# Spatial stage: staging of the depthwise bias for the Gelu activations on the scalar engine

A Trainium2 kernel in raw Bass, reviewed for correctness before it was run.

## The reference

~~~python
import numpy as np
import jax
import jax.numpy as jnp
def _softmax(x, axis=-1):
    return jax.nn.softmax(x, axis=axis)
def _gelu(x):
    return jax.nn.gelu(x, approximate=True)
def _silu(x):
    return jax.nn.silu(x)
def _sigmoid(x):
    return jax.nn.sigmoid(x)
def _layernorm(x, axis=-1, eps=1e-5):
    m = jnp.mean(x, axis=axis, keepdims=True)
    v = jnp.var(x, axis=axis, keepdims=True)
    return (x - m) / jnp.sqrt(v + eps)
def _scatter_add(tgt, idx, src, axis=0):
    return tgt.at[idx].add(src)
def _segment_sum(src, seg, n):
    return jax.ops.segment_sum(src, seg, n)
kernel_name = 'mk_conv_seq_d1_conv_nchw64_848e58'
def setup_inputs(seed: int = 0):
    np.random.seed(seed)
    _w = jnp.asarray
    def _rec_inputs():
        import jax
        import jax.numpy as jnp
        _gk = jax.random.key(seed)
        x = -0.000125 + 0.9999 * jax.random.normal(jax.random.fold_in(_gk, 1), (8, 64, 256, 256), jnp.float32)
        return x
    x = _rec_inputs()
    def _L0_conv_setup():
        import jax, jax.numpy as jnp
        import numpy as np
        from jax import lax
        P = 8
        DN = ('NCHW', 'OIHW', 'NCHW')
        key = jax.random.key(seed)
        ks = jax.random.split(key, 8)
        B, D, H, W = (8, 64, 256, 256)
        C = 4 * D
        return {'x': jax.random.normal(ks[0], (B, D, H, W), jnp.float32), 'w_in': jax.random.normal(ks[1], (C, D, 1, 1), jnp.float32) * 0.05, 'b_in': jax.random.normal(ks[2], (C,), jnp.float32) * 0.05, 'fft_filter': jnp.ones((C, 1, 1, P, P // 2 + 1), jnp.float32), 'w_dw': jax.random.normal(ks[3], (C, 1, 7, 7), jnp.float32) * 0.05, 'b_dw': jax.random.normal(ks[4], (C,), jnp.float32) * 0.05, 'w_out': jax.random.normal(ks[5], (D, C, 1, 1), jnp.float32) * 0.05, 'b_out': jax.random.normal(ks[6], (D,), jnp.float32) * 0.05}
    _L0_conv_all = _L0_conv_setup()
    _L0_conv_in = {k: v for k, v in _L0_conv_all.items() if k in ('w_in', 'b_in', 'fft_filter', 'w_dw', 'b_dw', 'w_out', 'b_out', )}
    del _L0_conv_all
    return {
        "x": x,
        "L0_conv_w_in": _L0_conv_in["w_in"],
        "L0_conv_b_in": _L0_conv_in["b_in"],
        "L0_conv_fft_filter": _L0_conv_in["fft_filter"],
        "L0_conv_w_dw": _L0_conv_in["w_dw"],
        "L0_conv_b_dw": _L0_conv_in["b_dw"],
        "L0_conv_w_out": _L0_conv_in["w_out"],
        "L0_conv_b_out": _L0_conv_in["b_out"],
    }
def reference(x, L0_conv_w_in, L0_conv_b_in, L0_conv_fft_filter, L0_conv_w_dw, L0_conv_b_dw, L0_conv_w_out, L0_conv_b_out):
    import jax
    import jax.numpy as jnp
    def _L0_conv_ref(x, w_in, b_in, fft_filter, w_dw, b_dw, w_out, b_out):
        import jax, jax.numpy as jnp
        import numpy as np
        from jax import lax
        P = 8
        DN = ('NCHW', 'OIHW', 'NCHW')
        B, D, H, W = x.shape
        C = w_in.shape[0]
        x = lax.conv_general_dilated(x, w_in, (1, 1), 'SAME', dimension_numbers=DN)
        x = x + b_in[None, :, None, None]
        xp = x.reshape(B, C, H // P, P, W // P, P).transpose(0, 1, 2, 4, 3, 5)
        xf = jnp.fft.rfft2(xp)
        xf = xf * fft_filter
        xp = jnp.fft.irfft2(xf, s=(P, P))
        x = xp.transpose(0, 1, 2, 4, 3, 5).reshape(B, C, H, W)
        x = lax.conv_general_dilated(x, w_dw, (1, 1), 'SAME', dimension_numbers=DN, feature_group_count=C)
        x = x + b_dw[None, :, None, None]
        x = jax.nn.gelu(x, approximate=False)
        x = lax.conv_general_dilated(x, w_out, (1, 1), 'SAME', dimension_numbers=DN)
        return x + b_out[None, :, None, None]
    def _gn(v, G=32, eps=1e-5):
        B_, C_, H_, W_ = v.shape
        g = v.reshape(B_, G, C_ // G, H_, W_)
        m = jnp.mean(g, axis=(2, 3, 4), keepdims=True)
        s = jnp.var(g, axis=(2, 3, 4), keepdims=True)
        return ((g - m) / jnp.sqrt(s + eps)).reshape(v.shape)
    def _ln_c(v, eps=1e-6):
        m = jnp.mean(v, axis=1, keepdims=True)
        s = jnp.var(v, axis=1, keepdims=True)
        return (v - m) / jnp.sqrt(s + eps)
    def _ln_t(v, eps=1e-5):
        m = jnp.mean(v, axis=-1, keepdims=True)
        s = jnp.var(v, axis=-1, keepdims=True)
        return (v - m) / jnp.sqrt(s + eps)
    def _to_tokens(v):
        B_, C_, H_, W_ = v.shape
        return v.reshape(B_, C_, H_ * W_).transpose(0, 2, 1)
    def _from_tokens(t, like):
        B_, C_, H_, W_ = like.shape
        return t.transpose(0, 2, 1).reshape(B_, C_, H_, W_)
    x = _L0_conv_ref(x, L0_conv_w_in, L0_conv_b_in, L0_conv_fft_filter, L0_conv_w_dw, L0_conv_b_dw, L0_conv_w_out, L0_conv_b_out)
    return x
_drawn_inputs = setup_inputs
def setup_inputs(seed=0):
    import zlib
    import numpy as np
    out = dict(_drawn_inputs(seed))
    spreads = {'L0_conv_fft_filter': (1.0, 0.2)}
    factors = {}
    for name, (base, spread) in spreads.items():
        noise = np.random.default_rng([zlib.crc32(name.encode()), seed]).standard_normal(out[name].shape)
        drawn = base * np.exp(spread * noise) if base else spread * noise
        out[name] = jnp.asarray(drawn.astype(out[name].dtype))
    for name, factor in factors.items():
        out[name] = (out[name] * factor).astype(out[name].dtype)
    return out
~~~

## The kernel before

This version passed the check below.

~~~python
from contextlib import ExitStack
import numpy as np
import concourse.bass as bass
from concourse import mybir
from concourse.alu_op_type import AluOpType as ALU
F32 = mybir.dt.float32
F32R = mybir.dt.float32r
ACT = mybir.ActivationFunctionType
PATCH = 8
TAPS = 7
HALO = TAPS // 2
SPREAD = PATCH + 2 * HALO
BLK_Y, BLK_X = 2 * PATCH, PATCH
PX = BLK_Y * BLK_X
REACH_Y, REACH_X = 2 * BLK_Y, 2 * BLK_X
REACH = REACH_Y * REACH_X
GRP = 4
IMG = 2
BANK = 512
def real(ap):
    return ap.bitcast(F32R)
class Named:
    def __init__(self, nc, ctx, stage):
        self.nc, self.ctx, self.stage = nc, ctx, stage
    def sbuf(self, name, shape):
        return self.ctx.enter_context(self.nc.sbuf_tensor(f"{self.stage}_{name}", shape, F32))
    def psum(self, name, shape):
        return self.ctx.enter_context(self.nc.psum_tensor(f"{self.stage}_{name}", shape, F32))
    def sem(self, name):
        return self.ctx.enter_context(self.nc.semaphore(f"{self.stage}_{name}"))
def build_composites(nc, filt_t, wdw_t, circ_c, shift_c, e_dram):
    freqs, C = filt_t.shape
    taps = wdw_t.shape[0]
    PP = PATCH * PATCH
    SS = SPREAD * SPREAD
    CQ = C // 4
    K_MM = 4 * BANK // C
    D_MM = 4 * BANK // CQ
    K_GROUPS = PP // K_MM
    D_GROUPS = -(-SS // D_MM)
    UNITS = CQ // GRP
    with ExitStack() as ctx:
        n = Named(nc, ctx, "comp")
        filt = n.sbuf("filt", [freqs, C])
        wdw = n.sbuf("wdw", [taps, C])
        circ_tab = n.sbuf("circ_tab", [freqs, PATCH, 2 * PATCH, PATCH])
        shift_tab = n.sbuf("shift_tab", [taps, SPREAD, 3 * TAPS, PATCH])
        circ = n.sbuf("circ", [PP, PP, C])
        shifted = n.sbuf("shifted", [PP, SS, CQ])
        lhs = n.sbuf("lhs", [PP, 2, GRP, 2, PP])
        stage = n.sbuf("stage", [128, 2, GRP, REACH_Y, REACH_X])
        ps = [n.psum(f"ps{i}", [128, 4, BANK]) for i in range(2)]
        loaded = n.sem("loaded")
        zeroed = n.sem("zeroed")
        mm_done = n.sem("mm_done")
        ev_act = n.sem("ev_act")
        ev_dve = n.sem("ev_dve")
        lhs_ready = n.sem("lhs_ready")
        comp_done = n.sem("comp_done")
        top_done = n.sem("top_done")
        bot_done = n.sem("bot_done")
        stored = [n.sem(f"stored{i}") for i in range(2)]
        block = ctx.enter_context(nc.Block())
        table0 = [K_GROUPS + q * D_GROUPS for q in range(4)]
        def groups_by(parity, upto):
            return (upto + 1 - parity) // 2
        def evacuate(eng, t, parity, copy):
            eng.wait_ge(mm_done, t + 1)
            if t < K_GROUPS:
                copy(circ[:, t * K_MM:(t + 1) * K_MM, :].rearrange("p a c -> p (a c)"),
                     ps[t % 2][0:PP, :, :].rearrange("p a c -> p (a c)")).then_inc((ev_dve, ev_act)[parity], 1)
            else:
                g = (t - K_GROUPS) % D_GROUPS
                cnt = min(D_MM, SS - g * D_MM)
                copy(shifted[:, g * D_MM:g * D_MM + cnt, :].rearrange("p a c -> p (a c)"),
                     ps[t % 2][0:PP, :, :].rearrange("p a c -> p (a c)")[:, 0:cnt * CQ]
                     ).then_inc((ev_dve, ev_act)[parity], 1)
        @block.sync
        def _(sp):
            sp.dma_start(filt[:], filt_t).then_inc(loaded, 16)
            sp.dma_start(wdw[:], wdw_t).then_inc(loaded, 16)
            sp.dma_start(circ_tab[:], circ_c).then_inc(loaded, 16)
            sp.dma_start(shift_tab[:], shift_c).then_inc(loaded, 16)
            for q in range(4):
                with sp.Fori(0, UNITS // 2) as i:
                    for k in range(2):
                        u = i * 2 + (q * UNITS + k)
                        sp.wait_ge(top_done, u * 2 + 2)
                        sp.wait_ge(bot_done, u * 2 + 2)
                        sp.dma_start(e_dram[u, :, :, :], stage[:, k].rearrange("p c r x -> p c (r x)")
                                     ).then_inc(stored[k], 16)
            for k in range(2):
                sp.wait_ge(stored[k], 16 * 2 * UNITS)
        @block.tensor
        def _(pe):
            pe.wait_ge(loaded, 64)
            def free(t):
                if t >= 2:
                    pe.wait_ge((ev_dve, ev_act)[t % 2], groups_by(t % 2, t - 1))
            for t in range(K_GROUPS):
                free(t)
                for m in range(K_MM):
                    y, x = divmod(t * K_MM + m, PATCH)
                    at = m * C
                    mm = pe.matmul(ps[t % 2][0:PP, at // BANK, at % BANK:at % BANK + C],
                                   circ_tab[:, x, PATCH - y:2 * PATCH - y, :].rearrange("p u v -> p (u v)"), filt[:, :],
                                   start=True, stop=True)
                mm.then_inc(mm_done, 1)
            for q in range(4):
                if q:
                    pe.wait_ge(comp_done, q * UNITS)
                    pe.wait_ge(top_done, 2 * q * UNITS)
                    pe.wait_ge(bot_done, 2 * q * UNITS)
                for g in range(D_GROUPS):
                    t = table0[q] + g
                    free(t)
                    for m in range(min(D_MM, SS - g * D_MM)):
                        Y, X = divmod(g * D_MM + m, SPREAD)
                        at = m * CQ
                        mm = pe.matmul(ps[t % 2][0:PP, at // BANK, at % BANK:at % BANK + CQ],
                                       shift_tab[:, X, SPREAD - 1 - Y:SPREAD - 1 - Y + PATCH, :]
                                       .rearrange("p u v -> p (u v)"),
                                       wdw[:, q * CQ:(q + 1) * CQ], start=True, stop=True)
                    mm.then_inc(mm_done, 1)
                pe.wait_ge(ev_dve, groups_by(0, table0[q] + D_GROUPS))
                pe.wait_ge(ev_act, groups_by(1, table0[q] + D_GROUPS))
                with pe.Fori(0, UNITS // 2) as i:
                    for k in range(2):
                        u = i * 2 + (q * UNITS + k)
                        pe.wait_ge(lhs_ready, u * 2 + 2)
                        if k == 1:
                            pe.wait_ge(top_done, u * 2 - 2)
                            pe.wait_ge(bot_done, u * 2 - 2)
                        else:
                            pe.wait_ge(top_done, u * 2)
                            pe.wait_ge(bot_done, u * 2)
                        for j in range(GRP):
                            mm = pe.matmul(ps[k][:, j // 2, (j % 2) * SS:(j % 2 + 1) * SS],
                                           lhs[:, k, j].rearrange("p h a -> p (h a)"),
                                           shifted[:, :, bass.ds(i * (2 * GRP) + (k * GRP + j), 1)]
                                           .rearrange("p a c -> p (a c)"),
                                           start=True, stop=True)
                        mm.then_inc(comp_done, 1)
        def composites(eng, q, part, done, copy, before):
            rows = slice(0, PP) if part == 0 else slice(PP, 128)
            r0 = PATCH * part
            with eng.Fori(0, UNITS // 2) as i:
                for k in range(2):
                    u = i * 2 + (q * UNITS + k)
                    before(i, k, u)
                    eng.wait_ge(comp_done, u + 1)
                    eng.wait_ge(stored[k], i * 16 + q * UNITS // 2 * 16)
                    for b in range(GRP // 2):
                        copy(stage[rows, k, 2 * b:2 * b + 2, r0:r0 + SPREAD, 0:SPREAD],
                             ps[k][rows, b, 0:2 * SS].rearrange("p (c r x) -> p c r x", c=2, x=SPREAD)
                             ).then_inc(done, 1)
        @block.scalar
        def _(act):
            act.wait_ge(zeroed, 1)
            for t in range(1, K_GROUPS, 2):
                evacuate(act, t, 1, act.copy)
            for q in range(4):
                for t in range(table0[q], table0[q] + D_GROUPS):
                    if t % 2 == 1:
                        evacuate(act, t, 1, act.copy)
                composites(act, q, 0, top_done, act.copy, lambda i, k, u: None)
        @block.vector
        def _(dve):
            dve.memset(stage[:], 0.0).then_inc(zeroed, 1)
            dve.wait_ge(zeroed, 1)
            for t in range(0, K_GROUPS, 2):
                evacuate(dve, t, 0, dve.tensor_copy)
            for q in range(4):
                for t in range(table0[q], table0[q] + D_GROUPS):
                    if t % 2 == 0:
                        evacuate(dve, t, 0, dve.tensor_copy)
                dve.wait_ge(ev_dve, groups_by(0, K_GROUPS))
                dve.wait_ge(ev_act, groups_by(1, K_GROUPS))
                def pick(i, k, u):
                    if k == 1:
                        dve.wait_ge(comp_done, u - 1)
                    else:
                        dve.wait_ge(comp_done, u)
                    for half in range(2):
                        dve.tensor_copy(lhs[:, k, :, half, :],
                                        circ[:, :, bass.ds(i * (2 * GRP) + (q * CQ + k * GRP), GRP)]
                                        .rearrange("p a c -> p c a")).then_inc(lhs_ready, 1)
                composites(dve, q, 1, bot_done, dve.tensor_copy, pick)
def conv_in(nc, x, w_in_t, h_dram):
    B, D, H, W = x.shape
    C = w_in_t.shape[1]
    PAIRS, BY, BX = B // IMG, H // BLK_Y, W // BLK_X
    HW, HX = W // 2, BX // 2
    STRIPS = PAIRS * BY
    BLKS = HX * IMG
    SETS = 2 * C * BLKS // (8 * BANK)
    PER = BLKS // SETS
    with ExitStack() as ctx:
        n = Named(nc, ctx, "cin")
        xs = n.sbuf("xs", [128, 2, IMG, BLK_Y, W])
        xsplit = n.sbuf("xsplit", [128, 2, IMG, HX, PX])
        hs = n.sbuf("hs", [128, 2, C, BLKS])
        w = n.sbuf("w", [128, C])
        whi = n.sbuf("whi", [128, C])
        wlo = n.sbuf("wlo", [128, C])
        ps = [n.psum(f"ps{i}", [128, 4, BANK]) for i in range(2)]
        w_loaded = n.sem("w_loaded")
        w_split = n.sem("w_split")
        x_loaded = [n.sem(f"x_loaded{i}") for i in range(2)]
        x_hi = n.sem("x_hi")
        x_round = n.sem("x_round")
        x_lo = n.sem("x_lo")
        mm_done = n.sem("mm_done")
        ev_act = n.sem("ev_act")
        ev_dve = n.sem("ev_dve")
        stored = [n.sem(f"stored{i}") for i in range(2)]
        block = ctx.enter_context(nc.Block())
        h_view = [h.rearrange("g p y f j b -> y f p g (j b)") for h in h_dram]
        @block.sync
        def _(sp):
            for half in range(2):
                sp.dma_start(w[64 * half:64 * half + D, :], w_in_t).then_inc(w_loaded, 16)
            def load(q, by, k, s):
                if s is not None:
                    sp.wait_ge(x_hi, s * (2 * IMG) - 2 * IMG)
                    sp.wait_ge(x_lo, s * (2 * IMG) - 2 * IMG)
                src = x[bass.ds(q * IMG, IMG), :, bass.ds(by * BLK_Y, BLK_Y), :].rearrange("i c r w -> c i (r w)")
                for half in range(2):
                    sp.dma_start(xs[64 * half:64 * half + D, k].rearrange("p i r w -> p i (r w)"), src
                                 ).then_inc(x_loaded[k], 16)
            def store(q, by, s, f):
                sp.wait_ge(ev_act, s * SETS + SETS // 2 * (f + 1))
                sp.wait_ge(ev_dve, s * SETS + SETS // 2 * (f + 1))
                for c0 in range(0, C, C // 2):
                    sp.dma_start(h_view[q][by, f, :, c0 // GRP:(c0 + C // 2) // GRP, :],
                                 hs[:, f, c0:c0 + C // 2, :].rearrange("p (g j) b -> p g (j b)", j=GRP)
                                 ).then_inc(stored[f], 16)
            load(0, 0, 0, None)
            for q in range(PAIRS):
                with sp.Fori(0, BY // 2 - 1) as i:
                    for k in range(2):
                        s = i * 2 + (q * BY + k)
                        load(q, i * 2 + (k + 1), 1 - k, s + 1)
                        for f in range(2):
                            store(q, i * 2 + k, s, f)
                for k in range(2):
                    by = BY - 2 + k
                    s = q * BY + by
                    if s + 1 < STRIPS:
                        load((s + 1) // BY, (s + 1) % BY, 1 - k, s + 1)
                    for f in range(2):
                        store(q, by, s, f)
            for f in range(2):
                sp.wait_ge(stored[f], 16 * 2 * STRIPS)
        @block.tensor
        def _(pe):
            pe.wait_ge(w_split, 2)
            with pe.Fori(0, STRIPS) as s:
                for f in range(2):
                    pe.wait_ge(x_hi, s * (2 * IMG) + (f + 1) * IMG)
                    pe.wait_ge(x_lo, s * (2 * IMG) + (f + 1) * IMG)
                    for t in range(SETS):
                        sem = (ev_act, ev_dve)[t % 2]
                        pe.wait_ge(sem, s * SETS + f * (SETS // 2) + t // 2)
                        for m in range(PER):
                            bx, img = divmod(t * PER + m, IMG)
                            out = ps[t % 2][:, m // 2, (m % 2) * C:(m % 2 + 1) * C]
                            lhs = real(xsplit[:, f, img, bx, :])
                            pe.matmul(out, lhs, real(whi[:, :]), start=True, stop=False)
                            mm = pe.matmul(out, lhs, real(wlo[:, :]), start=False, stop=True)
                        mm.then_inc(mm_done, 1)
        def split(eng, i, m, half):
            k, f = m // 2 % 2, m % 2
            eng.wait_ge(x_loaded[k], i * 32 + 32 * (m // 4 + 1))
            if m:
                eng.wait_ge(mm_done, i * (4 * SETS) + (m - 1) * SETS)
            for img in range(IMG):
                half(i * 8 + 2 * m + img, xs[:, k, img, :, f * HW:(f + 1) * HW].rearrange("p r (b x) -> p r b x", x=BLK_X),
                     xsplit[:, f, img].rearrange("p b (r x) -> p r b x", x=BLK_X))
        def evacuate(eng, s, f, parity, copy, done):
            eng.wait_ge(stored[f], s * 32)
            for t in range(parity, SETS, 2):
                eng.wait_ge(mm_done, s * (2 * SETS) + (f * SETS + t + 1))
                copy(hs[:, f, :, t * PER:(t + 1) * PER],
                     ps[parity][:, :, :].rearrange("p a (i c) -> p c (a i)", i=2)).then_inc(done, 1)
        @block.scalar
        def _(act):
            def body(i, last):
                for m in range(4):
                    if not (last and m == 3):
                        split(act, i, m + 1, act_half)
                    evacuate(act, i * 2 + m // 2, m % 2, 0, act.copy, ev_act)
            def act_half(n_before, xin, xout):
                act.copy(real(xout[0:64]), xin[0:64]).then_inc(x_hi, 1)
            split(act, 0, 0, act_half)
            with act.Fori(0, STRIPS // 2 - 1) as i:
                body(i, False)
            body(STRIPS // 2 - 1, True)
        @block.vector
        def _(dve):
            dve.wait_ge(w_loaded, 32)
            dve.tensor_copy(real(whi[:, :]), w[:, :]).then_inc(w_split, 1)
            dve.wait_ge(w_split, 1)
            dve.tensor_tensor(real(wlo[:, :]), w[:, :], whi[:, :], ALU.subtract).then_inc(w_split, 1)
            def body(i, last):
                for m in range(4):
                    if not (last and m == 3):
                        split(dve, i, m + 1, dve_half)
                    evacuate(dve, i * 2 + m // 2, m % 2, 1, dve.tensor_copy, ev_dve)
            def dve_half(n_before, xin, xout):
                dve.tensor_copy(real(xout[64:128]), xin[64:128]).then_inc(x_round, 1)
                dve.wait_ge(x_round, n_before + 1)
                dve.tensor_tensor(real(xout[64:128]), xin[64:128], xout[64:128], ALU.subtract).then_inc(x_lo, 1)
            split(dve, 0, 0, dve_half)
            with dve.Fori(0, STRIPS // 2 - 1) as i:
                body(i, False)
            body(STRIPS // 2 - 1, True)
def spatial(nc, b_in_r, b_dw_r, e_dram, h_dram, g_dram):
    PAIRS = len(h_dram)
    GROUPS, _, BY, _, _, HALF = h_dram[0].shape
    C = GROUPS * GRP
    ROW = 2 * HALF
    N = BY * ROW
    TY, TROW = BY + 1, ROW + IMG
    CUTS = [0, 6, 12, TY]
    BANKS = len(CUTS) - 1
    UNITS = GROUPS * PAIRS
    assert PAIRS % 2 == 0 and max(b - a for a, b in zip(CUTS, CUTS[1:])) * TROW <= BANK
    with ExitStack() as ctx:
        n = Named(nc, ctx, "sp")
        b_in = n.sbuf("b_in", [128, C])
        b_dw = n.sbuf("b_dw", [128, C])
        eraw = n.sbuf("eraw", [128, GRP, REACH_Y, 2, BLK_X])
        ehi = n.sbuf("ehi", [128, GRP, 2, REACH_Y, BLK_X])
        elo = n.sbuf("elo", [128, GRP, 2, REACH_Y, BLK_X])
        h = n.sbuf("h", [128, 2, BY, 2, GRP, HALF])
        hi = n.sbuf("hi", [128, 2, BY, 2, GRP, HALF])
        g = n.sbuf("g", [128, 2, GRP, TY * TROW])
        ps = [n.psum(f"ps{i}", [128, BANKS, BANK]) for i in range(2)]
        b_loaded = n.sem("b_loaded")
        e_loaded = n.sem("e_loaded")
        h_loaded = [n.sem(f"h_loaded{i}") for i in range(2)]
        e_hi = n.sem("e_hi")
        e_lo = n.sem("e_lo")
        h_hi = n.sem("h_hi")
        h_lo = n.sem("h_lo")
        mm_done = n.sem("mm_done")
        g_done = n.sem("g_done")
        stored = [n.sem(f"stored{i}") for i in range(2)]
        block = ctx.enter_context(nc.Block())
        @block.sync
        def _(sp):
            sp.dma_start(b_in[:], b_in_r.to_broadcast([128, C])).then_inc(b_loaded, 16)
            sp.dma_start(b_dw[:], b_dw_r.to_broadcast([128, C])).then_inc(b_loaded, 16)
            def load_e(c, first):
                if not first:
                    sp.wait_ge(e_lo, c * GRP)
                sp.dma_start(eraw[:].rearrange("p c r d x -> p c (r d x)"), e_dram[c, :, :, :]).then_inc(e_loaded, 16)
            def load_h(c, q, first):
                k = q % 2
                if not first:
                    sp.wait_ge(mm_done, (c * PAIRS + (q - 1)) * (GRP * BANKS))
                sp.dma_start(h[:, k].rearrange("p y f j b -> p (y f j b)"),
                             h_dram[q][c].rearrange("p y f j b -> p (y f j b)")).then_inc(h_loaded[k], 16)
            def store(c, q):
                sp.wait_ge(g_done, (c * PAIRS + (q + 1)) * (GRP * BANKS))
                sp.dma_start(g_dram[q][bass.ds(c * GRP, GRP)].rearrange("j p t -> p j t"), g[:, q % 2]
                             ).then_inc(stored[q % 2], 16)
            def step(c, last):
                for q in range(PAIRS):
                    if q + 1 < PAIRS:
                        load_h(c, q + 1, False)
                    elif not last:
                        load_e(c + 1, False)
                        load_h(c + 1, 0, False)
                    store(c, q)
            load_e(0, True)
            load_h(0, 0, True)
            with sp.Fori(0, GROUPS - 1) as c:
                step(c, False)
            step(GROUPS - 1, True)
            for k in range(2):
                sp.wait_ge(stored[k], 16 * (UNITS // 2))
        @block.vector
        def _(dve):
            dve.wait_ge(b_loaded, 32)
            with dve.Fori(0, GROUPS) as c:
                for q in range(PAIRS):
                    k = q % 2
                    dve.wait_ge(h_loaded[k], (c * (PAIRS // 2) + (q // 2 + 1)) * 16)
                    for j in range(GRP):
                        raw = h[:, k, :, :, j, :].rearrange("p y f b -> p (y f) b")
                        big = hi[:, k, :, :, j, :].rearrange("p y f b -> p (y f) b")
                        bias = b_in[:, bass.ds(c * GRP + j, 1)]
                        dve.tensor_scalar(real(big), raw, bias, None, ALU.add).then_inc(h_hi, 1)
                        dve.wait_ge(h_hi, c * (PAIRS * GRP) + (q * GRP + j + 1))
                        dve.scalar_tensor_tensor(real(raw), raw, bias, big, ALU.add, ALU.subtract
                                                 ).then_inc(h_lo, 1)
                    if q == 0:
                        dve.wait_ge(e_loaded, c * 16 + 16)
                        for j in range(GRP):
                            if True:
                                dve.wait_ge(mm_done, c * (PAIRS * GRP * BANKS))
                            raw = eraw[:, j].rearrange("p r d x -> p d r x")
                            dve.tensor_copy(real(ehi[:, j]), raw).then_inc(e_hi, 1)
                            dve.wait_ge(e_hi, c * GRP + (j + 1))
                            dve.tensor_tensor(real(elo[:, j]), raw, ehi[:, j], ALU.subtract).then_inc(e_lo, 1)
        @block.tensor
        def _(pe):
            with pe.Fori(0, GROUPS) as c:
                for q in range(PAIRS):
                    k = q % 2
                    for j in range(GRP):
                        u = q * GRP + j
                        pe.wait_ge(h_lo, c * (PAIRS * GRP) + (u + 1))
                        if q == 0:
                            pe.wait_ge(e_lo, c * GRP + (j + 1))
                        for b in range(BANKS):
                            if u < 2:
                                pe.wait_ge(g_done, c * (PAIRS * GRP * BANKS) + (u * BANKS + b + 1 - 2 * BANKS)
                                           if False else c * (PAIRS * GRP * BANKS))
                            else:
                                pe.wait_ge(g_done, c * (PAIRS * GRP * BANKS) + (u - 2) * BANKS + (b + 1))
                            t0, t1 = CUTS[b], CUTS[b + 1]
                            parts = [(dy, dx, e, v) for dy in range(2) for dx in range(2)
                                     for e, v in ((ehi, hi), (ehi, h), (elo, hi))]
                            for m, (dy, dx, e, v) in enumerate(parts):
                                r0, r1 = max(t0 - dy, 0), min(t1 - dy, BY)
                                out = ps[j % 2][:, b, 0:(t1 - t0) * TROW].rearrange("p (t c) -> p t c", c=TROW)
                                out = out[:, r0 + dy - t0:r1 + dy - t0, IMG * dx:IMG * dx + ROW]
                                mm = pe.matmul(out.rearrange("p t (f b) -> p t f b", f=2),
                                               real(e[:, j, dx, BLK_Y * dy:BLK_Y * (dy + 1), :]
                                                    .rearrange("p y x -> p (y x)")),
                                               real(v[:, k, r0:r1, :, j, :]),
                                               start=m == 0, stop=m == len(parts) - 1, skip_group_check=True)
                            mm.then_inc(mm_done, 1)
        @block.scalar
        def _(act):
            act.wait_ge(b_loaded, 32)
            with act.Fori(0, GROUPS) as c:
                for q in range(PAIRS):
                    act.wait_ge(stored[q % 2], (c * (PAIRS // 2) + q // 2) * 16)
                    for j in range(GRP):
                        for b in range(BANKS):
                            act.wait_ge(mm_done, c * (PAIRS * GRP * BANKS) + ((q * GRP + j) * BANKS + b + 1))
                            t0, t1 = CUTS[b] * TROW, CUTS[b + 1] * TROW
                            act.activation(g[:, q % 2, j, t0:t1], ps[j % 2][:, b, 0:t1 - t0], ACT.Gelu,
                                           bias=b_dw[:, bass.ds(c * GRP + j, 1)]).then_inc(g_done, 1)
def conv_out(nc, w_out_t, b_out_c, g_dram, y):
    PAIRS = len(g_dram)
    C = g_dram[0].shape[0]
    D = w_out_t.shape[1]
    B, _, H, W = y.shape
    TY, TX = H // BLK_Y, W // BLK_X
    TROW = (TX + 1) * IMG
    ROWN = TX * IMG
    N = TY * ROWN
    KH = C // 128
    XH = BLK_X // 2
    FIRST = BLK_Y - HALO
    ROWS = PAIRS * BLK_Y
    with ExitStack() as ctx:
        n = Named(nc, ctx, "cout")
        w = n.sbuf("w", [128, KH, D])
        whi = n.sbuf("whi", [128, KH, D])
        wlo = n.sbuf("wlo", [128, KH, D])
        bias = n.sbuf("bias", [D, 1])
        graw = n.sbuf("graw", [128, 2, KH, 2, TY * TROW])
        ghi = n.sbuf("ghi", [128, 2, KH, TY, ROWN])
        glo = n.sbuf("glo", [128, 2, KH, TY, ROWN])
        yb = n.sbuf("yb", [D, 2, IMG, TY, W])
        ps = [n.psum(f"ps{i}", [128, 2, BANK]) for i in range(4)]
        w_loaded = n.sem("w_loaded")
        w_split = n.sem("w_split")
        g_loaded = [n.sem(f"g_loaded{i}") for i in range(2)]
        g_hi = n.sem("g_hi")
        g_lo = n.sem("g_lo")
        mm_done = n.sem("mm_done")
        y_act = n.sem("y_act")
        y_dve = n.sem("y_dve")
        stored = [n.sem(f"stored{i}") for i in range(2)]
        block = ctx.enter_context(nc.Block())
        @block.sync
        def _(sp):
            sp.dma_start(w[:], w_out_t.rearrange("(f p) d -> p f d", p=128)).then_inc(w_loaded, 16)
            sp.dma_start(bias[:], b_out_c).then_inc(w_loaded, 16)
            def load(q, r, k, xh, first):
                row = q * BLK_Y + r
                if not first:
                    sp.wait_ge(g_hi, row * BLK_X + (2 * xh - 2))
                    sp.wait_ge(g_lo, row * BLK_X + (2 * xh - 2))
                late = k
                if late:
                    px, t0 = (r - FIRST) * BLK_X + 2 * xh, TROW
                else:
                    px, t0 = (r + HALO) * BLK_X + 2 * xh, 0
                for f in range(KH):
                    sp.dma_start(graw[:, xh % 2, f], g_dram[q][f * 128:(f + 1) * 128, bass.ds(px, 2), t0:t0 + TY * TROW]
                                 ).then_inc(g_loaded[xh % 2], 16)
            def store(q, r, k):
                row = q * BLK_Y + r
                sp.wait_ge(y_act, (row + 1) * BLK_X)
                sp.wait_ge(y_dve, (row + 1) * BLK_X)
                for img in range(IMG):
                    dst = y[bass.ds(q * IMG + img, 1)].rearrange("i d (t s) w -> (i d) t s w", s=BLK_Y)
                    sp.dma_start(dst[:, :, bass.ds(r, 1), :].rearrange("d t s w -> d t (s w)"), yb[:, k, img]
                                 ).then_inc(stored[k], 16)
            def row_step(q, r, k, late, next_row, ahead=True):
                for xh in range(1, XH):
                    load(q, r, late, xh, False)
                if next_row is not None:
                    nq, nr, nlate = next_row
                    load(nq, nr, nlate, 0, False)
                store(q, r, k)
            load(0, 0, 0, 0, True)
            for q in range(PAIRS):
                with sp.Fori(0, FIRST // 2) as i:
                    for k in range(2):
                        row_step(q, i * 2 + k, k, 0, (q, i * 2 + (k + 1), 0))
                for r in range(FIRST // 2 * 2, BLK_Y):
                    nxt = (q, r + 1, int(r + 1 >= FIRST)) if r + 1 < BLK_Y else (q + 1, 0, 0)
                    row_step(q, r, r % 2, int(r >= FIRST), nxt if nxt[0] < PAIRS else None)
            for k in range(2):
                sp.wait_ge(stored[k], 16 * IMG * (ROWS // 2))
        def window(xx, k):
            c0 = IMG if xx < HALO else 0
            return graw[:, xx // 2 % 2, :, xx % 2].rearrange("p f (t c) -> p f t c", c=TROW)[:, :, :, c0:c0 + ROWN]
        def arrived(eng, row, i, k, xx):
            eng.wait_ge(g_loaded[xx // 2 % 2], (row * 2 + (xx // 4 + 1)) * (16 * KH))
        def place(xx, k, half):
            x = (xx - HALO) % BLK_X
            v = yb[:, k].rearrange("p i t (c x) -> p i t c x", x=BLK_X)
            return v[:, :, half * (TY // 2):(half + 1) * (TY // 2), :, x].rearrange("p i t c -> p (t c) i")
        @block.tensor
        def _(pe):
            pe.wait_ge(w_split, 2)
            with pe.Fori(0, ROWS) as row:
                for xx in range(BLK_X):
                    pe.wait_ge(g_hi, row * BLK_X + (xx + 1))
                    pe.wait_ge(g_lo, row * BLK_X + (xx + 1))
                    if xx < 4:
                        pe.wait_ge(y_act, row * BLK_X if xx == 0 else row * BLK_X)
                        pe.wait_ge(y_dve, row * BLK_X if xx == 0 else row * BLK_X)
                    else:
                        pe.wait_ge(y_act, row * BLK_X + (xx - 3))
                        pe.wait_ge(y_dve, row * BLK_X + (xx - 3))
                    for half in range(2):
                        t0, t1 = half * TY // 2, (half + 1) * TY // 2
                        parts = [(f, a, v) for f in range(KH) for a, v in ((whi, ghi), (whi, glo), (wlo, ghi))]
                        for m, (f, a, v) in enumerate(parts):
                            mm = pe.matmul(ps[xx % 4][0:D, half, :], real(a[:, f, :]),
                                           real(v[:, xx % 2, f, t0:t1, :].rearrange("p t c -> p (t c)")),
                                           start=m == 0, stop=m == len(parts) - 1)
                    mm.then_inc(mm_done, 1)
        def used(eng, row, xx):
            if xx >= 2:
                eng.wait_ge(mm_done, row * BLK_X + (xx - 1))
            else:
                eng.wait_ge(mm_done, row * BLK_X)
        @block.scalar
        def _(act):
            def finish(row, i, k, xx):
                act.wait_ge(mm_done, row * BLK_X + (xx + 1))
                act.wait_ge(stored[k], i * (16 * IMG))
                act.activation(place(xx, k, 0), ps[xx % 4][0:D, 0, :].rearrange("p (c i) -> p c i", i=IMG),
                               ACT.Identity, bias=bias[:, 0:1]).then_inc(y_act, 1)
            act.wait_ge(w_loaded, 32)
            with act.Fori(0, ROWS // 2) as i:
                order = [(k, xx) for k in range(2) for xx in range(BLK_X)]
                for m, (k, xx) in enumerate(order):
                    row = i * 2 + k
                    arrived(act, row, i, k, xx)
                    used(act, row, xx)
                    act.copy(real(ghi[:, xx % 2]), window(xx, k)).then_inc(g_hi, 1)
                    if xx:
                        finish(row, i, k, xx - 1)
                    if xx == BLK_X - 1:
                        finish(row, i, k, xx)
        @block.vector
        def _(dve):
            def finish(row, i, k, xx):
                dve.wait_ge(mm_done, row * BLK_X + (xx + 1))
                dve.wait_ge(stored[k], i * (16 * IMG))
                dve.tensor_scalar(place(xx, k, 1), ps[xx % 4][0:D, 1, :].rearrange("p (c i) -> p c i", i=IMG),
                                  bias[:, 0:1], None, ALU.add).then_inc(y_dve, 1)
            dve.wait_ge(w_loaded, 32)
            dve.tensor_copy(real(whi[:]), w[:]).then_inc(w_split, 1)
            dve.wait_ge(w_split, 1)
            dve.tensor_tensor(real(wlo[:]), w[:], whi[:], ALU.subtract).then_inc(w_split, 1)
            with dve.Fori(0, ROWS // 2) as i:
                for k in range(2):
                    for xx in range(BLK_X):
                        row = i * 2 + k
                        dve.wait_ge(g_hi, row * BLK_X + (xx + 1))
                        dve.tensor_tensor(real(glo[:, xx % 2]), window(xx, k), ghi[:, xx % 2], ALU.subtract
                                          ).then_inc(g_lo, 1)
                        if xx:
                            finish(row, i, k, xx - 1)
                        if xx == BLK_X - 1:
                            finish(row, i, k, xx)
def program(nc, x, w_in_t, b_in_r, filt_t, wdw_t, b_dw_r, w_out_t, b_out_c, circ_c, shift_c, y):
    B, D, H, W = x.shape
    C = w_in_t.shape[1]
    PAIRS, BY, BX = B // IMG, H // BLK_Y, W // BLK_X
    e_dram = nc.dram_tensor("composites", [C // GRP, 128, GRP, REACH], F32).ap()
    h_dram = [nc.dram_tensor(f"hidden{q}", [C // GRP, 128, BY, 2, GRP, BX // 2 * IMG], F32).ap() for q in range(PAIRS)]
    g_dram = [nc.dram_tensor(f"gelu{q}", [C, 128, (BY + 1) * (BX + 1) * IMG], F32).ap() for q in range(PAIRS)]
    build_composites(nc, filt_t, wdw_t, circ_c, shift_c, e_dram)
    conv_in(nc, x, w_in_t, h_dram)
    spatial(nc, b_in_r, b_dw_r, e_dram, h_dram, g_dram)
    conv_out(nc, w_out_t, b_out_c, g_dram, y)
def shape_constants():
    ky, kx, xi, u, x = np.ogrid[0:PATCH, 0:PATCH // 2 + 1, 0:PATCH, 0:2 * PATCH, 0:PATCH]
    twice = np.where((kx == 0) | (kx == PATCH // 2), 1.0, 2.0)
    circ = twice * np.cos(2 * np.pi * ((ky * u + kx * (x - xi)) % PATCH) / PATCH) / (PATCH * PATCH)
    i, j, X, u, x = np.ogrid[0:TAPS, 0:TAPS, 0:SPREAD, 0:3 * TAPS, 0:PATCH]
    shift = (u == TAPS + i) & (x == X - (TAPS - 1) + j)
    return (circ.reshape((-1,) + circ.shape[2:]).astype(np.float32),
            shift.reshape((-1,) + shift.shape[2:]).astype(np.float32))
def kernel(x, L0_conv_w_in, L0_conv_b_in, L0_conv_fft_filter, L0_conv_w_dw, L0_conv_b_dw, L0_conv_w_out,
           L0_conv_b_out):
    import concourse.bacc as bacc
    from concourse.bass_utils import run_bass_kernel_spmd
    x = np.ascontiguousarray(x)
    C = L0_conv_w_in.shape[0]
    circ, shift = shape_constants()
    rows = np.ascontiguousarray
    arrays = {
        "x": x,
        "w_in_t": rows(np.asarray(L0_conv_w_in).reshape(C, -1).T),
        "b_in_r": rows(np.asarray(L0_conv_b_in).reshape(1, C)),
        "filt_t": rows(np.asarray(L0_conv_fft_filter).reshape(C, -1).T),
        "wdw_t": rows(np.asarray(L0_conv_w_dw).reshape(C, -1).T),
        "b_dw_r": rows(np.asarray(L0_conv_b_dw).reshape(1, C)),
        "w_out_t": rows(np.asarray(L0_conv_w_out).reshape(-1, C).T),
        "b_out_c": rows(np.asarray(L0_conv_b_out).reshape(-1, 1)),
        "circ_c": circ,
        "shift_c": shift,
    }
    nc = bacc.Bacc("TRN2", target_bir_lowering=False, num_devices=1)
    args = [nc.dram_tensor(name, a.shape, mybir.dt.from_np(a.dtype), kind="ExternalInput").ap()
            for name, a in arrays.items()]
    y = nc.dram_tensor("y", x.shape, F32, kind="ExternalOutput").ap()
    program(nc, *args, y)
    return run_bass_kernel_spmd(nc, [arrays], core_ids=[0]).results[0]["y"]
~~~

## The change

The change gives the spatial stage a small `[128, GRP]` SBUF tile holding the depthwise biases of the current channel group. At the top of each group trip the scalar engine copies the group's four columns out of `b_dw`, then waits for that copy on its own semaphore `bias_here`. The sixteen channel passes of the trip then take their bias from fixed columns `bias[:, j:j + 1]`. The activation's pointer operand therefore no longer needs a register-computed address.

~~~diff
--- before.py
+++ after.py
@@ -336,9 +336,11 @@
         h = n.sbuf("h", [128, 2, BY, 2, GRP, HALF])
         hi = n.sbuf("hi", [128, 2, BY, 2, GRP, HALF])
         g = n.sbuf("g", [128, 2, GRP, TY * TROW])
         ps = [n.psum(f"ps{i}", [128, BANKS, BANK]) for i in range(2)]
+        bias = n.sbuf("bias", [128, GRP])
         b_loaded = n.sem("b_loaded")
+        bias_here = n.sem("bias_here")
         e_loaded = n.sem("e_loaded")
         h_loaded = [n.sem(f"h_loaded{i}") for i in range(2)]
         e_hi = n.sem("e_hi")
         e_lo = n.sem("e_lo")
@@ -437,16 +439,18 @@
         @block.scalar
         def _(act):
             act.wait_ge(b_loaded, 32)
             with act.Fori(0, GROUPS) as c:
+                act.copy(bias[:, :], b_dw[:, bass.ds(c * GRP, GRP)]).then_inc(bias_here, 1)
+                act.wait_ge(bias_here, c + 1)
                 for q in range(PAIRS):
                     act.wait_ge(stored[q % 2], (c * (PAIRS // 2) + q // 2) * 16)
                     for j in range(GRP):
                         for b in range(BANKS):
                             act.wait_ge(mm_done, c * (PAIRS * GRP * BANKS) + ((q * GRP + j) * BANKS + b + 1))
                             t0, t1 = CUTS[b] * TROW, CUTS[b + 1] * TROW
                             act.activation(g[:, q % 2, j, t0:t1], ps[j % 2][:, b, 0:t1 - t0], ACT.Gelu,
-                                           bias=b_dw[:, bass.ds(c * GRP + j, 1)]).then_inc(g_done, 1)
+                                           bias=bias[:, j:j + 1]).then_inc(g_done, 1)
 def conv_out(nc, w_out_t, b_out_c, g_dram, y):
     PAIRS = len(g_dram)
     C = g_dram[0].shape[0]
     D = w_out_t.shape[1]
~~~

## The check

The check is the build for the chip, then a run in the instruction-level simulator with its race detector on. The run must end, and the outputs must be finite and agree with the reference within bounds. The ways it can end:

A. it passes
B. a data race: two accesses to the same memory (SBUF, PSUM or DRAM) that nothing orders, a PSUM bank conflict among them
C. a semaphore race: a wait that different increments can meet, or an increment or clear that is not ordered with a wait and can change what the wait sees
D. deadlock or hang: instructions wait on each other for ever, whether the build finds the cycle, the simulator stops, or the run times out
E. NaN or inf turns up in an output or on the way
F. wrong values: finite, but they differ from the reference by more than the check allows
G. a read of memory that was never written or still holds another tile's data, or an access out of bounds
H. the build refuses the kernel: no space, an operand or instruction that the hardware rules do not allow, or a check of the builder such as low-precision accumulation
I. the chip stops the program with an error

## The review, before the run

Only the scalar stream of `spatial` changes, along with one tile and one semaphore. Sizes: C = 256, GRP = 4, GROUPS = 64, PAIRS = 4, BANKS = 3. That is 4·4·3 = 48 activations per trip.

**Copy to activation (write, then read).** `act.copy(bias[:, :], ...)` increments `bias_here`, and `act.wait_ge(bias_here, c + 1)` follows. There is one increment per trip and 64 in all, so trip c waits for exactly its own copy. Only ACT increments or waits on this semaphore, and nothing clears it. The wait is needed, because the Trainium skill's VectorE page reports that an unguarded same-engine read-after-write is stale, including a ScalarE result used as the next op's scale. This direction is closed.

**Activation to next copy (read, then write).** `bias` has a single slot, and trip c+1 overwrites all four columns. The copy is the first instruction of the trip, with no wait in front of it, so earlier waits must supply the order.

- The last wait of trip c is `mm_done` ≥ 48c + 48.
- PE's last matmul group there is u = 15, b = 2. It waited for `g_done` ≥ 48c + 13·3 + 3 = 48c + 42.
- ACT therefore has semaphore proof that 42 of its 48 activations finished.
- The other six, u = 14 and u = 15, read `bias[:, 2:3]` and `bias[:, 3:4]`.
- The copy writes those columns with no wait on `g_done` ≥ 48(c + 1).
- The `stored` wait comes after the copy. For q = 0 it would cover only the store of q = 2 in any case.
- The first `mm_done` wait of the new trip would carry the proof, since PE waits `g_done` ≥ 48(c + 1) for u < 2. It also comes after the copy.

Only ACT's in-order issue separates these accesses. A strict FIFO very likely reads the old bias before the later write lands, so values should survive. The detector may still demand a completion wait. The rest of the kernel offers no precedent. Its same-engine reuses such as `raw`, `ehi` and `xsplit` are all covered by a semaphore, directly or through PE. This place deserves the least trust.

**Other buffers.** `b_dw` is loaded once, and `act.wait_ge(b_loaded, 32)` covers both loads. `g` is still guarded by `stored[q % 2]`. `ps[j % 2]` is still guarded by `mm_done` on one side and `g_done` on the other. `g_done` still counts 48 per trip, because the copy increments a different semaphore, so PE and SP waits are unchanged.

**Deadlock.** The new wait depends only on the copy just issued by the same engine, and that copy has no wait. No cycle is added.

**Scope and names.** `bias` inside the vector function is a local that hides the tile only there. The scalar function assigns no `bias`, so it reads the tile. The SBUF name `sp_bias` does not clash with `cout_bias`.

**Build rules.** The tile adds 16 bytes per partition to about 127 KiB. The operands are fp32 at aligned addresses. A dynamic slice of width GRP already appears as a `tensor_copy` input. The activation bias is still a `[128, 1]` operand.

**Values.** Column j holds `b_dw[:, c*GRP + j]`, the same number as before. The tile is written in full before its first read, so there is no unwritten or NaN read. An fp32 copy does not change the value.

The doubt is whether the detector accepts issue order for a read followed by a write on one engine. The missing reverse half of the handshake on a one-slot tile tips the balance.

A 0.43, B 0.52, C 0.01, D 0.01, E 0.003, F 0.01, G 0.005, H 0.01, I 0.002

Forecast: B

## The result

The version failed with a data race.

~~~text
RaceCondition: Single-core race (core 0)
WRITE(sp_bias) without proper synchronization with prior op READ(sp_bias) which is Activation instruction #704, but this WRITE is only synchronized with Activation instructions through #701.
Prior Instruction I-4055 : ACT Activation wait:S[sp_mm_done]>=R[Activation_tmp_4052] out=[dt.float32@sp_g_set+7524:[[8976, 128], [1, 330]]] in=[dt.float32@sp_ps0_set+1024:[[1536, 128], [1, 330]], dt.float32@sp_bias_set+2:[[4, 128], [1, 1]], 1, 0] func=ActivationFunctionType.Gelu  update:S[sp_g_done]++1
Current Instruction I-3852 : ACT TensorCopy out=[dt.float32@sp_bias_set:[[4, 128], [1, 4]]] in=[dt.float32@sp_b_dw_set:R[Activation_tmp_3857][[256, 128], [1, 4]]]  update:S[sp_bias_here]++1
~~~

## The repair

A later version passed the same check. Against the failing version:

~~~diff
--- before.py
+++ after.py
@@ -438,8 +438,9 @@
                             mm.then_inc(mm_done, 1)
         @block.scalar
         def _(act):
-            act.wait_ge(b_loaded, 32)
             with act.Fori(0, GROUPS) as c:
+                act.wait_ge(g_done, c * (PAIRS * GRP * BANKS))
+                act.wait_ge(b_loaded, 32)
                 act.copy(bias[:, :], b_dw[:, bass.ds(c * GRP, GRP)]).then_inc(bias_here, 1)
                 act.wait_ge(bias_here, c + 1)
                 for q in range(PAIRS):
~~~

## Why

The change added a one-slot tile `bias` that the scalar engine rewrites at the top of each channel-group trip:

`act.copy(bias[:, :], b_dw[:, bass.ds(c * GRP, GRP)]).then_inc(bias_here, 1)`

The wait after it, `act.wait_ge(bias_here, c + 1)`, orders this copy before the activations that read it. No wait orders the last six of those reads before the next trip's copy. The version before had no such hazard, because its activations read `b_dw`, which is loaded once and never rewritten.

**What the scalar engine has proof of.** A trip holds PAIRS·GRP·BANKS = 4·4·3 = 48 activations, each incrementing `g_done`.
- The last wait of a trip before the next copy is on `mm_done`.
- The matmul group behind it is u = 15, b = 2. It was issued after PE waited for `g_done` ≥ 48c + (15 − 2)·3 + 3 = 48c + 42.
- Completion is therefore known for 42 of the 48 activations.
- The remaining six are u = 14, which reads column 2, and u = 15, which reads column 3.
- Columns 0 and 1 are covered, since their last readers are u = 12 and u = 13.

**The message matches this count.** The named activation reads `sp_bias_set+2`, so j = 2, and bank offset 1024, so b = 2. Its output offset is 7524 = 4488 + 2·1122 + 792. That means an odd q, j = 2 and the cut at row 12.

Before this loop the scalar stream holds 146 copies in `build_composites` (18 evacuations and 128 composite copies). It holds 512 more in `conv_in` (8 for each of 64 strips), 658 in all.
- Counting from one, trip 0's copy is #659 and its first activation is #660.
- The 42nd activation is #701, which is u = 13, b = 2.
- The 45th is #704, which is u = 14, b = 2 (q = 3).

The numbers agree with "only synchronized with Activation instructions through #701". The writer is the copy of trip 1. Its printed line carries no wait.

**The repair.** The effective line is

`act.wait_ge(g_done, c * (PAIRS * GRP * BANKS))`

placed before the copy. At c = 1 it asks for 48, which is every activation of trip 0. At c = 0 it asks for 0 and passes. Each activation increments `g_done` on completion, so the wait proves that all readers are done before the tile is overwritten. That is a real ordering and not merely a way to silence the check.

It adds no deadlock. The 48 activations stand earlier in the same stream, and nothing they need depends on the new copy.

Moving `act.wait_ge(b_loaded, 32)` into the loop asks for the same value of a semaphore that only the two loads raise. By the code it plays no part in removing this race. The repair without that move was not run.

**Not settled.** The message names one of the six unproved readers. Why the detector names #704 and not another is not shown. Whether any value would have been wrong is not shown either, because the run stopped at the race.

## On a chip

Nothing shown settles this. By the Trainium skill's PSUM page the ScalarE queue is strict FIFO, so the old bias was probably read before the later copy's write landed, but the skill also says back-to-back ACTIVATEs overlap. For two compute instructions on one engine it reports stale data for an unguarded write followed by a read, and gives no measurement of a read followed by a write.

## The review in hindsight

The review forecast B and named the exact place. The step that decided it was following the last `mm_done` wait back through PE to `g_done` ≥ 48c + 42. That gave six unproved readers, on columns 2 and 3. The tool's #701 and #704 are the 42nd and 45th activations of trip 0, so this count is confirmed to the instruction. The review also saw that the next trip's first `mm_done` wait, which would have carried the proof, comes after the copy, and that the `stored` wait for q = 0 comes after it too and would not have carried the proof.

It left 0.43 on a pass, because it did not know whether the detector takes one engine's issue order as enough for a read followed by a write. It looked for a precedent in the passing kernel and found every same-engine reuse covered by a semaphore. That was the right evidence to weigh, and it left the question open because the passing kernel holds no unguarded case that would show what the detector accepts.

One figure is slightly off: the stage's SBUF before the new tile comes to 128,064 bytes per partition, about 125 KiB, not 127 KiB. This has no bearing on the result.

## What to carry to other kernels

When a change stages loop-varying data in a one-slot tile, check both directions: the write before this trip's reads, and this trip's reads before the next trip's write. The detector did not accept one engine's program order for the second direction here; the version with a wait on a completion semaphore passed. Where another engine's handshake seems to cover the reuse, compute the value it proves at the point of the write. A two-deep PSUM rotation left the last two channel passes, six activations of 48, unproved.
